# A change to a kernel

A Trainium2 kernel in Tile. Each change is traced through the code before it is run; then its result is given, and at the end why.

## The inputs

The reference program's inputs, by name, type and shape:

~~~text
x: float32 [2708, 128]
adj: float32 [2708, 2708]
L0_gnn_embed: float32 [128, 128]
L0_gnn_layer: float32 [256, 128]
L0_gnn_embed_bias: float32 [128]
L0_gnn_layer_bias: float32 [128]
L1_gnn_msg_w: float32 [128, 256]
L1_gnn_msg_b: float32 [128]
L1_gnn_upd_w: float32 [128, 256]
L1_gnn_upd_b: float32 [128]
L1_gnn_ln_w: float32 [128]
L1_gnn_ln_b: float32 [128]
L2_gnn_weights: float32 [128, 128]
L3_gnn_W_self: float32 [128, 128]
L3_gnn_W_neigh: float32 [128, 128]
~~~

## The kernel

This version passes the check below. Parts that the changes do not touch are left out, as marked.

~~~python
from contextlib import ExitStack
import concourse.bass as bass
import concourse.tile as tile
from concourse import mybir
from concourse.masks import make_identity
from concourse._compat import with_exitstack
F32 = mybir.dt.float32
F32R = mybir.dt.float32r
BF16 = mybir.dt.bfloat16
F16 = mybir.dt.float16
F8 = mybir.dt.float8e4
I32 = mybir.dt.int32
# ... lines 13 to 18 left out
P = 128
D = 128
BANK = 512
# ... lines 22 to 24 left out
LN_EPS = 1e-5
ROWS = 4
BLOCK = 4
# ... lines 28 to 36 left out
WIDE = 5
# ... lines 38 to 58 left out
):
    nc = tc.nc
    N = x_in.shape[0]
    T = -(-N // P)
    NP = T * P
    full = N // P
    rest = N - full * P
# ... lines 66 to 68 left out
    halves = [(0, N2), (N2, N)]
# ... lines 70 to 77 left out
    hT = state.tile([P, NP], F32, name="hT")
# ... lines 79 to 103 left out
    w2_w = load(w2, "w2_w")
# ... lines 105 to 109 left out
    ln_wr = load_row(ln_w, "ln_wr")
# ... lines 111 to 113 left out
    deg = state.tile([P, T], F32, name="deg")
# ... lines 115 to 189 left out
            ps = ps_one.tile([P, BANK], F32, tag="one", name=f"hTp{g}")
# ... lines 191 to 196 left out
            ps = ps_one.tile([P, BANK], F32, tag="one", name=f"nt{g}")
# ... lines 198 to 207 left out
    def part_d(s, sl):
        return s[:, sl].unsqueeze(2).to_broadcast([P, sl.stop - sl.start, D])
    def adj_times(pool, y, yT):
        accs = [
            ps_big.tile([P, HALF], F32, tag="big", name=f"acc{i}")
            for i in range(-(-len(cuts) // 3))
        ]
# ... lines 215 to 233 left out
        wide = st.enter_context(tc.tile_pool(name="wide0", bufs=1))
        stats.append(st.enter_context(tc.tile_pool(name="stats0", bufs=1)))
# ... lines 236 to 238 left out
        yT = wide.tile([P, NP], F32, name="yT0")
# ... lines 240 to 279 left out
        ps = ps_one.tile([P, BANK], F32, tag="one", name="nsq")
# ... lines 281 to 300 left out
    with ExitStack() as st:
        wide = st.enter_context(tc.tile_pool(name="wide1", bufs=1))
        stats.append(st.enter_context(tc.tile_pool(name="stats1", bufs=1)))
# ... lines 304 to 307 left out
            parts_p = st_m.enter_context(tc.tile_pool(name="parts", bufs=2))
            stage_p = st_m.enter_context(tc.tile_pool(name="stage", bufs=2))
            gelu_p = st_m.enter_context(tc.tile_pool(name="gelu", bufs=2))
            acc_p = st_m.enter_context(tc.tile_pool(name="accs", bufs=2))
# ... lines 312 to 317 left out
                    ps = ps_one.tile([P, BANK], F32, tag="one", name=f"sd{c0}{j}")
# ... lines 319 to 329 left out
                a = split.tile([P, N], F32, tag="row", name=f"row{t}")
                nc.sync.dma_start(out=a[:n, :], in_=adj[t * P : t * P + n, :])
                p3 = parts_p.tile([P, 3, N], BF16, tag="parts", name=f"parts{t}")
# ... lines 333 to 399 left out
    with ExitStack() as st:
        wide = st.enter_context(tc.tile_pool(name="wide2", bufs=1))
        stats.append(st.enter_context(tc.tile_pool(name="stats2", bufs=1)))
# ... lines 403 to 405 left out
        yT = wide.tile([P, NP], F32, name="yT2")
# ... lines 407 to 411 left out
            ps = ps_one.tile([P, BANK], F32, tag="one", name=f"yp{g}")
# ... lines 413 to 426 left out
        clipped = stat()
        nc.vector.tensor_scalar_max(clipped, deg, 1.0)
        rdeg = recip(clipped)
        def add_self(sl, ps):
            nc.vector.tensor_add(x[:, sl, :], x[:, sl, :], ps)
# ... lines 432 to 445 left out
def gnn_stack_kernel(ctx: ExitStack, tc: tile.TileContext, *args: bass.AP):
    nc = tc.nc
    N = args[0].shape[0]
# ... lines 449 to 476 left out
):
    nc = tc.nc
    N = x_in.shape[0]
    T = -(-N // P)
    NP = T * P
    full = N // P
    rest = N - full * P
    assert T <= 22
    blocks = [(t, min(t + BLOCK, T)) for t in range(0, T, BLOCK)]
    def rows(t):
# ... lines 487 to 492 left out
    state = ctx.enter_context(tc.tile_pool(name="state", bufs=1))
# ... lines 494 to 496 left out
    mask = state.tile([P, T, N], F8, name="mask")
    held = ExitStack()
    upper = held.enter_context(tc.tile_pool(name="upper", bufs=1))
    h = upper.tile([P, T, D], F32, name="h")
    hT_held = ExitStack()
    hT = hT_held.enter_context(tc.tile_pool(name="turned", bufs=1, side="right")).tile(
# ... lines 503 to 509 stand in the diff
    cut = [0, min(4, full), min(12, full), full]
    for g, (t0, t1) in enumerate(zip(cut, cut[1:])):
# ... lines 512 to 518 left out
    def load(src, name, queue, more=0):
# ... lines 520 to 554 left out
        base=0,
# ... lines 556 to 562 left out
        base=0,
# ... lines 564 to 570 left out
        base=0,
# ... lines 572 to 583 left out
    deg = state.tile([P, T], F32, name="deg")
    val = state.tile([P, T], F32, name="val")
# ... lines 586 to 594 left out
    def part_d(s, sl):
        return s[:, sl].unsqueeze(2).to_broadcast([P, sl.stop - sl.start, D])
    def row_of(r, n):
        return r.unsqueeze(1).to_broadcast([P, n, D])
    nb = len(blocks)
# ... lines 600 to 605 left out
    msg_w, msg_br, upd_w, upd_br, ln_wr, ln_br, w2_w, self_w, neigh_w = (
        const.tile([P, src.shape[0] // P, D] if len(src.shape) > 1 else [P, D], F32, name=name)
        for src, name in (
            (msg_wt, "msg_w"),
            (msg_b, "msg_br"),
            (upd_wt, "upd_w"),
# ... lines 612 to 622 left out
        for w, src in (
            (msg_w, msg_wt),
            (upd_w, upd_wt),
            (w2_w, w2),
            (self_w, w_self),
            (neigh_w, w_neigh),
        ):
            nc.gpsimd.dma_start(out=w, in_=src.rearrange("(a p) o -> p a o", p=P))
        for r, src in ((msg_br, msg_b), (upd_br, upd_b), (ln_wr, ln_w), (ln_br, ln_b)):
# ... lines 632 to 634 left out
    def root_of(a, r, q):
        nc.vector.tensor_scalar(
            r.bitcast(I32), a.bitcast(I32), -0.5, float(0x5F3759DF), op0=ALU.mult, op1=ALU.add
# ... lines 638 to 641 left out
        nc.vector.scalar_tensor_tensor(r, q, 5.0, r, op0=ALU.add, op1=ALU.mult)
        nc.vector.scalar_tensor_tensor(q, r, -(0.375**3) / 2, r, op0=ALU.mult, op1=ALU.mult)
# ... lines 644 to 653 stand in the diff
    stage_p = held.enter_context(tc.tile_pool(name="stage", bufs=3))
    with ExitStack() as st:
        words_p = st.enter_context(tc.tile_pool(name="words", bufs=2))
        left_p = st.enter_context(tc.tile_pool(name="left", bufs=2))
        wide = st.enter_context(tc.tile_pool(name="wide0", bufs=1))
        small = st.enter_context(tc.tile_pool(name="small", bufs=1))
        pair_p = st.enter_context(tc.tile_pool(name="pair", bufs=2))
# ... lines 661 to 664 left out
        own = h
        spare = tmp.rearrange("p t d -> p (t d)")
        yT = v.rearrange("p t d -> p (t d)")
# ... lines 668 to 737 left out
        def normal_tiles(sl, name, copy, after=None):
# ... lines 739 to 747 left out
            ps = ps_one.tile([P, BANK], F32, tag="one", name=f"hTp{name}")
# ... lines 749 to 753 left out
        def tiles_times(sl, aT, w, name, mirrored=False):
            n = sl.stop - sl.start
            ps = ps_one.tile([P, BANK], F32, tag="one", name=name)
# ... lines 757 to 767 left out
            ps = ps_one.tile([P, BANK], F32, tag="one", name=f"wt{name}")
# ... lines 769 to 824 left out
            pk = ps_two.tile([P, BANK], F32, tag="two", name=f"pk{b}")
# ... lines 826 to 840 left out
            ps = ps_one.tile([P, BANK], F32, tag="one", name=f"wp{b}")
# ... lines 842 to 846 left out
        def find_words(b, key, after=None):
# ... lines 848 to 947 left out
            real = small.tile([P, half, SLOTS], F32, tag="left", name=f"real{sl.start}")[:, :n, :]
# ... lines 949 to 990 left out
            po = ps_one.tile([P, BANK], F32, tag="one", name=f"po{sl.start}")
# ... lines 992 to 1006 left out
        def pack_edges(b, after=None):
            t0, t1 = blocks[b]
            n = t1 - t0
            px = ps_one.tile([P, BANK], F32, tag="one", name=f"ex{b}")
# ... lines 1011 to 1013 left out
                before = pair_p.tile([P, EDGES], F16, tag="before", name=f"before{t}")
# ... lines 1015 to 1070 left out
            return ps_one.tile([P, BANK], F32, tag="one", name=f"nsq{bs[0]}"), blocks[bs[0]][0]
        def begin_product(b):
            return ps_acc.tile([P, BANK], F32, tag="acc", name=f"acc{b}")
        def add_product(b, acc, ts, after=None):
            sl = cols(*blocks[b])
            w = sl.stop - sl.start
            for t in ts:
                for k in range(3):
# ... lines 1079 to 1085 stand in the diff
                        )
            return last
        def end_product(b, acc, sums):
            t0, t1 = blocks[b]
# ... lines 1090 to 1097 left out
            ps, first = sums
# ... lines 1099 to 1119 left out
            pd = ps_one.tile([P, BANK], F32, tag="one", name=f"nd{sl.start}")
# ... lines 1121 to 1145 left out
        def update(bs, copy, after):
            sl = slice(blocks[bs[0]][0], blocks[bs[-1]][1])
            f, ca, cb = node("f")[:, sl], node("ca"), node("cb")
            _, r, n = norm(node("sq")[:, sl], sl, "u")
            log_factor(node("nsq")[:, sl], f, sl)
            moebius(f, r, n, node("dot")[:, sl], y2_layer, ca[:, sl], cb[:, sl], sl)
            for b in bs:
                g = groups[b]
                n = g.stop - g.start
                for t in range(g.start, g.stop):
                    nc.vector.scalar_tensor_tensor(
                        x[:, t, :], own[:, t, :], ca[:, t : t + 1], x[:, t, :], op0=ALU.mult,
                        op1=ALU.add,
                    )
                for t in range(g.start, g.stop):
                    nc.vector.scalar_tensor_tensor(
                        x[:, t, :], layer_b, cb[:, t : t + 1], x[:, t, :], op0=ALU.mult,
                        op1=ALU.add,
                    )
                for t in range(g.start, g.stop):
                    nc.vector.bn_stats(bst[:, t, :], x[:, t, :])
            formed = normal_form(sl)
            for b in bs:
                g = groups[b]
                n = g.stop - g.start
                normal_tiles(g, f"m{b}", copy, after)
                ps = tiles_times(g, hT, msg_w[:, 1, :], f"d{b}", mirrored=True)
                d = v[:, g, :]
                nc.scalar.copy(d, ps)
                for table, end in ((d_early, first_half), (d_hbm, T)):
                    if g.stop <= end:
                        nc.sync.dma_start(
                            out=table[(end - g.stop) * P : (end - g.start) * P, :].rearrange(
                                "(t p) d -> p t d", p=P
                            ),
                            in_=d,
                        )
            return formed
# ... lines 1184 to 1188 left out
        for sl in (slice(0, cut[2]), slice(cut[2], T)):
# ... lines 1190 to 1201 left out
        for t0 in range(0, T, 3):
# ... lines 1203 to 1207 left out
            ps = ps_one.tile([P, BANK], F32, tag="one", name=f"u{t0}")
# ... lines 1209 to 1230 left out
        ca, cb, w1, w2_ = (node(name) for name in ("ca", "cb", "th", "kap"))
        _, r, n = norm(node("sq"), every, "u")
# ... lines 1233 to 1238 left out
        nc.vector.scalar_tensor_tensor(w1, w2_, y2_embed, w1, op0=ALU.mult, op1=ALU.add)
        log_factor(w1, f, every)
        nc.vector.tensor_mul(ca, ca, f)
        scaled = nc.vector.tensor_mul(cb, cb, f)
        for g in pieces[:3] if nb > 1 else ():
            read_piece(1, g)
        for g, sl in enumerate(groups):
# ... lines 1246 to 1252 left out
            left = left_p.tile([P, BLOCK, D], F32, tag="left", name=f"left{g}")
# ... lines 1254 to 1258 left out
        for g, sl in enumerate(groups):
# ... lines 1260 to 1262 left out
        halves = [slice(0, first_half), slice(first_half, T)]
# ... lines 1264 to 1324 left out
    def start_products(name):
        return [
            ps_acc.tile([P, BANK], F32, tag="acc", name=f"{name}{b}") for b in range(len(blocks))
        ]
    def group_times(sl, pairs, name):
        n = sl.stop - sl.start
        ps = ps_one.tile([P, BANK], F32, tag="one", name=name)
        for k, t in enumerate(range(sl.start, sl.stop)):
            for j, (aT, w) in enumerate(pairs):
                nc.tensor.matmul(
                    ps[:, k * D : (k + 1) * D],
                    aT[:, t * P : (t + 1) * P],
                    w,
                    start=(j == 0),
                    stop=(j == len(pairs) - 1),
                )
        return ps[:, : n * D].rearrange("p (n d) -> p n d", d=D)
    plan = []
# ... lines 1343 to 1349 stand in the diff
    def at_time(when, *steps, gap=0.0):
# ... lines 1351 to 1359 stand in the diff
            lambda: nc.vector.tensor_scalar(
                r.bitcast(I32), a.bitcast(I32), -0.5, float(0x5F3759DF), op0=ALU.mult, op1=ALU.add
# ... lines 1362 to 1369 left out
                q, r, -(0.375**3) / 2, r, op0=ALU.mult, op1=ALU.mult
            ),
# ... lines 1372 to 1377 stand in the diff
    def check_half(t, k, when):
        n = rows(t)
        c0, c1 = ((0, middle), (middle, N))[k]
        row = hT[:n, k * middle : k * middle + c1 - c0]
        eq = {}
        def fetch():
            nc.sync.dma_start(out=row, in_=adj[t * P : t * P + n, c0:c1])
        def equal():
            eq[0] = count_p.tile([P, middle], F8, tag="eq", name=f"eq{t}_{k}")
# ... lines 1387 to 1390 left out
        def add_up():
            nc.scalar.activation(
                eq[0][:n, : c1 - c0],
                eq[0][:n, : c1 - c0],
# ... lines 1395 to 1397 left out
            )
        at_time(when - 8.0, fetch)
# ... lines 1400 to 1406 stand in the diff
        of_tile = [{} for _ in range(T)]
        def prelude(g, when):
            sl = groups[g]
            n = sl.stop - sl.start
            box = {}
            def sources():
                box["s"] = group_times(sl, [(hT, msg_w[:, 0, :])], f"s{g}")
# ... lines 1414 to 1420 left out
            for k, t in enumerate(range(sl.start, sl.stop, 2)):
                two = slice(t, min(t + 2, sl.stop))
# ... lines 1423 to 1438 stand in the diff
            at_time(when + 4.0, own_rows)
            at_time(
                when + 5.5,
                lambda: nc.vector.tensor_add(tmp[:, sl, :], box["own"], row_of(upd_br, n)),
                lambda: nc.vector.tensor_add(x[:, sl, :], x[:, sl, :], row_of(ln_br, n)),
                gap=0.7,
# ... lines 1445 to 1453 left out
        def messages(t, pair_u, k, when):
# ... lines 1455 to 1458 left out
            def begin():
                g = gath_p.tile([P, HEAD - EARLY, D], F32, tag="g", name=f"g{t}")
                gather(g, head_c[:, t, :], n)
                gt = gath_p.tile([P, nq, D], F32, tag="gt", name=f"gt{t}")
                gather(gt, tail_c[:, t, :], P)
                box["g"], box["gt"] = g, gt
# ... lines 1465 to 1473 left out
            def edge_sources():
                ps = ps_one.tile([P, BANK], F32, tag="one", name=f"msg{t}")
                box["ps"] = ps
                for q in range(nq):
                    for k in range(3):
# ... lines 1479 to 1485 stand in the diff
            def add_early():
                nc.vector.tensor_add(
# ... lines 1488 to 1519 left out
            def with_own():
                u = pair_u()[0][:, k, :]
                nc.vector.scalar_tensor_tensor(
                    u, box["ps"][:, :D], val[:, t : t + 1], tmp[:, t, :], op0=ALU.mult,
                    op1=ALU.add,
                )
            def activate():
                u = pair_u()[0][:, k, :]
                nc.scalar.activation(u, u, AF.Gelu)
# ... lines 1529 to 1534 stand in the diff
                )
            at_time(when - 10.2, begin)
# ... lines 1537 to 1553 left out
        def update(t0, n, pair_u, when):
            sl = slice(t0, t0 + n)
            box = {}
            def begin(which):
                def step():
                    src, total = (
                        pair_u() if which == "u" else (x[:, sl, :], box["total"])
                    )
                    name = f"{which}{t0}"
                    for tag in ("nm", "ssq", "a", "r", "q"):
                        box[tag] = group_p.tile([P, n], F32, tag=tag, name=f"{tag}{name}")
                    nc.vector.tensor_scalar_mul(box["nm"], total, -1.0 / D)
                return step
            def squares(which):
                def step():
                    src = pair_u()[0] if which == "u" else x[:, sl, :]
                    for k in range(n):
                        junk = group_p.tile(
                            [P, D], F32, tag="junk", name=f"j{which}{t0}_{k}", bufs=1
                        )
                        nc.scalar.activation(
                            junk,
                            src[:, k, :],
                            AF.Square,
                            bias=box["nm"][:, k : k + 1],
                            accum_out=box["ssq"][:, k : k + 1],
                        )
                return step
            def root(when):
                def scaled():
                    nc.vector.tensor_scalar(
                        box["a"], box["ssq"], 1.0 / D, LN_EPS, op0=ALU.mult, op1=ALU.add
                    )
                def step(k):
                    return lambda: root_steps(box["a"], box["r"], box["q"])[k]()
                def offset():
                    nc.vector.tensor_mul(box["nm"], box["nm"], box["r"])
                at_time(when, scaled, *(step(k) for k in range(8)), offset, gap=0.2)
            def identity():
                u = pair_u()[0]
                for k in range(n):
                    nc.scalar.activation(
# ... lines 1596 to 1599 left out
                        scale=box["r"][:, k : k + 1],
# ... lines 1601 to 1604 left out
            def add_rows():
                u = pair_u()[0]
                box["total"] = group_p.tile([P, n], F32, tag="total", name=f"totx{t0}")
# ... lines 1608 to 1617 left out
            def relu():
                for k in range(n):
                    nc.scalar.activation(
                        h[:, t0 + k, :],
                        x[:, t0 + k, :],
                        AF.Relu,
# ... lines 1624 to 1633 stand in the diff
            at_time(when + 3.6, identity)
            at_time(when + 4.6, weights, add_rows, begin("x"), gap=0.4)
            at_time(when + 5.9, squares("x"))
# ... lines 1637 to 1647 stand in the diff
                    for b in range(len(blocks)):
# ... lines 1649 to 1655 stand in the diff
                        )
                at_time(when, step)
        accs = start_products("two")
        period = 8.75
        arrival = [t * period for t in range(T)]
        if rest:
            arrival[T - 1] = arrival[T - 2] + 6.25
# ... lines 1663 to 1714 stand in the diff
            ))
            widen(0)
# ... lines 1717 to 1747 stand in the diff
            for k in range(2):
# ... lines 1749 to 1763 stand in the diff
            my = box[b]
            def scaled():
                my["new"] = of_block("new", b)
                nc.vector.tensor_mul(my["new"], products[b], part_d(val, sl))
            def added():
                nc.vector.scalar_tensor_tensor(
                    x[:, sl, :], my["new"], 0.0, x[:, sl, :], op0=ALU.max, op1=ALU.add
# ... lines 1771 to 1778 stand in the diff
                far, ssq, nb, a, r = (my[tag] for tag in ("far", "ssq", "nb", "a", "r"))
                halves = my["halves"]
                (
                    lambda: nc.vector.tensor_sub(far, halves[:, :, 1], halves[:, :, 4]),
                    lambda: nc.vector.tensor_add(ssq, halves[:, :, 2], halves[:, :, 5]),
                    lambda: nc.vector.tensor_mul(far, far, far),
                    lambda: nc.vector.tensor_add(nb, halves[:, :, 1], halves[:, :, 4]),
# ... lines 1786 to 1792 left out
                    lambda: nc.vector.scalar_tensor_tensor(
                        nb, nb, -0.5, r, op0=ALU.mult, op1=ALU.mult
                    ),
                )[k]()
            def relu():
                my["h"] = of_block("h", b)
                for k, t in enumerate(range(sl.start, sl.stop)):
                    nc.scalar.activation(
# ... lines 1801 to 1822 stand in the diff
            n = sl.stop - sl.start
            ps = ps_one.tile([P, BANK], F32, tag="one", name=f"self{b}")
            for k in range(n):
                nc.tensor.matmul(
                    ps[:, k * D : (k + 1) * D],
                    box[b]["hT"][:, k * P : (k + 1) * P],
                    self_w[:, 0, :],
                    start=True,
                    stop=True,
                )
            box[b]["self"] = ps[:, : n * D].rearrange("p (n d) -> p n d", d=D)
        def add_self(b):
            sl = groups[b]
# ... lines 1836 to 1848 stand in the diff
                nc.sync.dma_start(
# ... lines 1850 to 1852 left out
            if rest and sl.stop == T:
                nc.sync.dma_start(out=out[full * P :, :], in_=x[:rest, full, :])
        def check(t, when):
# ... lines 1856 to 1865 stand in the diff
                    val[:n, t : t + 1],
                    None,
                    op0=ALU.is_equal,
                    op1=ALU.add,
# ... lines 1870 to 1931 stand in the diff
            at_time(
                end + 3.7 * b,
                lambda b=b: [add_pair(t, [b]) for t in range(late, T)],
# ... lines 1935 to 1938 left out
            )
# ... lines 1940 to 1945 stand in the diff
    ("adj", False),
# ... lines 1947 to 1961 left out
def kernel(**inputs):
# ... lines 1963 to 1969 left out
    for name, transposed in _INS:
# ... lines 1971 to 1974 left out
        args.append(nc.dram_tensor(full_name, a.shape, _mybir.dt.from_np(a.dtype), kind="ExternalInput").ap())
    args.append(
        nc.dram_tensor("out_0_dram", inputs["x"].shape, _mybir.dt.float32, kind="ExternalOutput").ap()
# ... lines 1978 to 1982 left out
~~~

## The check

Each version is built for the chip and then run in the instruction-level simulator with its race detector on. The run must end, and the outputs must be finite and agree with the reference within bounds. A version can fail by a data race, a semaphore race, a deadlock, NaN or inf, wrong values, a read of memory that it has not written, or a refusal by the build. The simulator fills memory that was never written with NaN and refuses most reads of bytes that still belong to an earlier tile. Tile gives a tile its slot at its first write; tiles of one tag take their slots in the order in which the code first writes them, while other ready work may be reordered; a deadlock over slots is found when the kernel is built. The race detector takes semaphore waits and drains, with what follows from them, as order. Queue order serves between TensorE's matmuls and transposes, except in the row-tile case below; on another engine it does not order a compute instruction's write after an earlier compute instruction's read, whatever the distance. It also counts as data races, when nothing orders them, two engines on one PSUM bank and 32-partition quadrant, reads included; two matmuls from different row tiles of one tiling mode into one bank and quadrant; and two Pool instructions in which different Q7 cores both read or both write the same 16 partitions, the cores being counted from each operand's start partition. A wait on an engine's compute instruction covers its earlier compute instructions. Most reads of SBUF or PSUM bytes last written under another tensor's name are refused, padding included.

## Change 1, to the kernel above

~~~diff
--- before.py
+++ after.py
@@ -503,7 +503,20 @@
         [P, NP], F32, name="hT"
     )
     tmp = upper.tile([P, T, D], F32, name="tmp")
-    parts = upper.tile([P, T, 3, D], BF16, name="parts")
+    parted = min(16, T)
+    parts_held = ExitStack()
+    parts_low = parts_held.enter_context(tc.tile_pool(name="parted", bufs=1, side="right")).tile(
+        [P, parted, 3, D], BF16, name="parts"
+    )
+    parts_high = upper.tile([P, max(1, T - parted), 3, D], BF16, name="partsh")
+    def part_of(t, k):
+        one = t if isinstance(t, slice) else slice(t, t + 1)
+        assert one.stop <= parted or one.start >= parted
+        p = parts_low if one.stop <= parted else parts_high
+        low = 0 if one.stop <= parted else parted
+        if isinstance(t, slice):
+            return p[:, t.start - low : t.stop - low, k, :]
+        return p[:, t - low, k, :]
     groups = [slice(t0, t1) for t0, t1 in blocks]
     if rest:
         nc.vector.memset(x[:, full, :], 0.0)
@@ -644,10 +657,10 @@
         nc.vector.tensor_mul(q, q, a)
         return nc.vector.scalar_tensor_tensor(r, q, 0.5625, r, op0=ALU.add, op1=ALU.mult)
     def split(src, sl, left):
-        nc.scalar.copy(parts[:, sl, 0, :], src[:, sl, :])
-        nc.vector.tensor_sub(left, src[:, sl, :], parts[:, sl, 0, :])
-        nc.scalar.copy(parts[:, sl, 1, :], left)
-        nc.vector.tensor_sub(parts[:, sl, 2, :], left, parts[:, sl, 1, :])
+        nc.scalar.copy(part_of(sl, 0), src[:, sl, :])
+        nc.vector.tensor_sub(left, src[:, sl, :], part_of(sl, 0))
+        nc.scalar.copy(part_of(sl, 1), left)
+        nc.vector.tensor_sub(part_of(sl, 2), left, part_of(sl, 1))
     unchecked = list(range(T))
     EACH = 4 * BANK // (EARLY * D)
     early_d = []
@@ -1079,7 +1092,7 @@
                     with queue_behind(after):
                         last = nc.tensor.matmul(
                             acc[:, :w],
-                            parts[:, t, k, :],
+                            part_of(t, k),
                             mask[:, t, sl],
                             start=(t == 0 and k == 0),
                             stop=(t == T - 1 and k == 2),
@@ -1343,7 +1356,7 @@
     late_hold = ExitStack()
     wide_one, wide_mask = [], {}
     def widen(t):
-        pool = wide_one[0] if t % WIDE == 0 else wide_one[1]
+        pool = wide_one[0] if t % WIDE < 2 else wide_one[1]
         m = pool.tile([P, N], F32R, tag=f"wm{t % WIDE}", name=f"wm{t}")
         nc.scalar.copy(m, mask[:, t, :])
         wide_mask[t] = m
@@ -1351,9 +1364,8 @@
         for k, step in enumerate(steps):
             plan.append((when + k * gap, len(plan), step))
     def carry_out():
-        with tc.manual_schedule():
-            for _, _, step in sorted(plan, key=lambda p: p[:2]):
-                step()
+        for _, _, step in sorted(plan, key=lambda p: p[:2]):
+            step()
         plan.clear()
     def root_steps(a, r, q):
         return [
@@ -1372,6 +1384,39 @@
             lambda: nc.vector.tensor_mul(q, q, a),
             lambda: nc.vector.scalar_tensor_tensor(r, q, 0.5625, r, op0=ALU.add, op1=ALU.mult),
         ]
+    def root_of_one(a, r, q, scaled):
+        return [
+            lambda: nc.vector.tensor_scalar(
+                r.bitcast(I32), a.bitcast(I32), -0.5, float(0x5F3759DF), op0=ALU.mult, op1=ALU.add
+            ),
+            lambda: nc.vector.tensor_scalar_mul(scaled, a, -(0.375**3) / 2),
+            lambda: nc.vector.scalar_tensor_tensor(q, r, a, r, op0=ALU.mult, op1=ALU.mult),
+            lambda: nc.vector.scalar_tensor_tensor(
+                q, q, -10.0 / 3, q, op0=ALU.add, op1=ALU.mult
+            ),
+            lambda: nc.vector.scalar_tensor_tensor(r, q, 5.0, r, op0=ALU.add, op1=ALU.mult),
+            lambda: nc.vector.scalar_tensor_tensor(q, r, scaled, r, op0=ALU.mult, op1=ALU.mult),
+            lambda: nc.vector.scalar_tensor_tensor(r, q, 0.5625, r, op0=ALU.add, op1=ALU.mult),
+        ]
+    def form_of_one(rows_of, my, pool_of, name):
+        def begin():
+            pool = pool_of()
+            my["halves"] = pool.tile([P, 6], F32, tag="h1", name=f"h{name}")
+            my["mv"] = pool.tile([P, 2], F32, tag="mv1", name=f"mv{name}")
+            for tag in ("a", "r", "q", "sc", "nb"):
+                my[tag] = pool.tile([P, 1], F32, tag=f"{tag}1", name=f"{tag}{name}")
+            nc.vector.bn_stats(my["halves"], rows_of())
+        def root(k):
+            return lambda: root_of_one(my["a"], my["r"], my["q"], my["sc"])[k]()
+        return [
+            begin,
+            lambda: nc.vector.bn_aggr(my["mv"], my["halves"]),
+            lambda: nc.vector.tensor_scalar_add(my["a"], my["mv"][:, 1:2], LN_EPS),
+            *(root(k) for k in range(7)),
+            lambda: nc.vector.scalar_tensor_tensor(
+                my["nb"], my["mv"][:, 0:1], -1.0, my["r"], op0=ALU.mult, op1=ALU.mult
+            ),
+        ]
     count_p = held.enter_context(tc.tile_pool(name="count", bufs=2))
     middle = -(-N // 2)
     middle += middle % 2
@@ -1400,7 +1445,10 @@
         at_time(when, equal)
         at_time(when + 1.2, add_up)
     group_p = held.enter_context(tc.tile_pool(name="group", bufs=3))
-    with ExitStack() as st_m:
+    planned = ExitStack()
+    planned.enter_context(tc.manual_schedule())
+    st_m = ExitStack()
+    if True:
         hot_p = st_m.enter_context(tc.tile_pool(name="hot", bufs=3))
         gath_p = st_m.enter_context(tc.tile_pool(name="gath", bufs=4))
         small = st_m.enter_context(tc.tile_pool(name="small1", bufs=2))
@@ -1423,16 +1471,16 @@
                 def first_part(two=two, t=t):
                     left = group_p.tile([P, 2, D], F32, tag="left", name=f"lefts{t}", bufs=2)
                     box[t] = left[:, : two.stop - two.start, :]
-                    nc.scalar.copy(parts[:, two, 0, :], v[:, two, :])
+                    nc.scalar.copy(part_of(two, 0), v[:, two, :])
                 at_time(
                     when + 2.3 + 0.5 * k,
                     first_part,
                     lambda two=two, t=t: nc.vector.tensor_sub(
-                        box[t], v[:, two, :], parts[:, two, 0, :]
+                        box[t], v[:, two, :], part_of(two, 0)
                     ),
-                    lambda two=two, t=t: nc.scalar.copy(parts[:, two, 1, :], box[t]),
+                    lambda two=two, t=t: nc.scalar.copy(part_of(two, 1), box[t]),
                     lambda two=two, t=t: nc.vector.tensor_sub(
-                        parts[:, two, 2, :], box[t], parts[:, two, 1, :]
+                        part_of(two, 2), box[t], part_of(two, 1)
                     ),
                     gap=0.6,
                 )
@@ -1479,7 +1527,7 @@
                         nc.tensor.matmul(
                             ps[:, q * D : (q + 1) * D],
                             r_all[:, t, q * P : (q + 1) * P],
-                            parts[:, t, k, :],
+                            part_of(t, k),
                             start=(k == 0),
                             stop=(k == 2),
                         )
@@ -1529,6 +1577,9 @@
             def with_old():
                 u, total = pair_u()
                 u = u[:, k, :]
+                if total is None:
+                    nc.vector.tensor_add(u, u, h[:, t, :])
+                    return
                 nc.vector.scalar_tensor_tensor(
                     u, u, 1.0, h[:, t, :], op0=ALU.mult, op1=ALU.add,
                     accum_out=total[:, k : k + 1],
@@ -1624,10 +1675,10 @@
                         bias=box["nm"][:, k : k + 1],
                         scale=box["r"][:, k : k + 1],
                     )
-                nc.scalar.copy(parts[:, sl, 0, :], h[:, sl, :])
+                nc.scalar.copy(part_of(sl, 0), h[:, sl, :])
             def second():
                 box["left"] = group_p.tile([P, n, D], F32, tag="left", name=f"leftx{t0}", bufs=2)
-                nc.vector.tensor_sub(box["left"], h[:, sl, :], parts[:, sl, 0, :])
+                nc.vector.tensor_sub(box["left"], h[:, sl, :], part_of(sl, 0))
             at_time(when, begin("u"))
             at_time(when + 0.2, squares("u"))
             root(when + 1.5)
@@ -1637,11 +1688,38 @@
             root(when + 7.2)
             at_time(when + 9.3, relu)
             at_time(when + 10.6, second)
-            at_time(when + 11.1, lambda: nc.scalar.copy(parts[:, sl, 1, :], box["left"]))
+            at_time(when + 11.1, lambda: nc.scalar.copy(part_of(sl, 1), box["left"]))
             at_time(
                 when + 11.6,
-                lambda: nc.vector.tensor_sub(parts[:, sl, 2, :], box["left"], parts[:, sl, 1, :]),
-            )
+                lambda: nc.vector.tensor_sub(part_of(sl, 2), box["left"], part_of(sl, 1)),
+            )
+        def update_one(t, pair_u, when):
+            my, mine = {}, {}
+            def own():
+                return pair_u()[0][:, 0, :]
+            def scaled(src, dst, box):
+                nc.vector.tensor_scalar(
+                    dst, src, box["r"], box["nb"], op0=ALU.mult, op1=ALU.add
+                )
+            def positive(k):
+                nc.vector.tensor_scalar_max(part_of(t, k), own(), 0.0)
+            def left():
+                nc.vector.scalar_tensor_tensor(
+                    own(), own(), 0.0, part_of(t, 0), op0=ALU.max, op1=ALU.subtract
+                )
+            steps = [
+                *form_of_one(own, my, lambda: group_p, f"u{t}"),
+                lambda: scaled(own(), own(), my),
+                lambda: nc.vector.tensor_mul(own(), own(), ln_wr),
+                lambda: nc.vector.tensor_add(x[:, t, :], x[:, t, :], own()),
+                *form_of_one(lambda: x[:, t, :], mine, lambda: group_p, f"x{t}"),
+                lambda: scaled(x[:, t, :], own(), mine),
+                lambda: positive(0),
+                left,
+                lambda: nc.vector.tensor_copy(part_of(t, 1), own()),
+                lambda: nc.vector.tensor_sub(part_of(t, 2), own(), part_of(t, 1)),
+            ]
+            at_time(when, *steps, gap=0.2)
         def share(t, whens):
             for k, when in enumerate(whens):
                 def step(k=k):
@@ -1649,7 +1727,7 @@
                         sl = cols(*blocks[b])
                         nc.tensor.matmul(
                             accs[b][:, : sl.stop - sl.start],
-                            parts[:, t, k, :],
+                            part_of(t, k),
                             mask[:, t, sl],
                             start=(t == 0 and k == 0),
                             stop=False,
@@ -1663,52 +1741,71 @@
         for g in range(len(groups)):
             prelude(g, -14.0 + 6.5 * g if g < 3 else arrival[2 * g - 5] + 3.0)
         last_pair = 2 * ((T - 1) // 2)
+        singles = max(0, last_pair - 2)
         checked = 0
         for t0 in range(0, T, 2):
             n = min(2, T - t0)
             base = arrival[t0]
-            box = {}
-            def pair_u(box=box, t0=t0, n=n):
-                if not box:
-                    box["u"] = small.tile([P, n, D], F32, tag="u", name=f"u{t0}")
-                    box["total"] = group_p.tile([P, n], F32, tag="total", name=f"totu{t0}")
-                return box["u"], box["total"]
-            for k in range(n):
-                messages(t0 + k, pair_u, k, arrival[t0 + k])
-            update(t0, n, pair_u, arrival[t0 + n - 1] + 4.5)
-            if t0 >= 4:
+            if t0 >= singles:
+                for t in range(t0, t0 + n):
+                    box = {}
+                    def one_u(box=box, t=t):
+                        if not box:
+                            box["u"] = small.tile([P, 1, D], F32, tag="u", name=f"u{t}")
+                        return box["u"], None
+                    messages(t, one_u, 0, arrival[t])
+                    update_one(t, one_u, arrival[t] + 4.5)
+            else:
+                box = {}
+                def pair_u(box=box, t0=t0, n=n):
+                    if not box:
+                        box["u"] = small.tile([P, n, D], F32, tag="u", name=f"u{t0}")
+                        box["total"] = group_p.tile([P, n], F32, tag="total", name=f"totu{t0}")
+                    return box["u"], box["total"]
+                for k in range(n):
+                    messages(t0 + k, pair_u, k, arrival[t0 + k])
+                update(t0, n, pair_u, arrival[t0 + n - 1] + 4.5)
+            if 4 <= t0 < singles:
                 share(t0 - 3, [base + 2.2, base + 4.0, base + 5.3])
-            if t0 >= 2:
                 share(t0 - 2, [base + 10.9, base + 12.3, base + 13.6])
-            if 8 <= t0 < last_pair - 2:
-                for when in (1.2, 9.8):
+            elif 0 < t0 < singles:
+                share(t0 - 2, [base + 10.9, base + 12.3, base + 13.6])
+            if 6 <= t0 < last_pair:
+                for when in (1.2, 9.8) if t0 > 6 else (9.8,):
                     for k in range(2):
                         check_half(checked, k, base + when + 0.9 * k)
                     checked += 1
         unchecked = list(range(checked, T))
-        share(last_pair - 1, [arrival[T - 1] + 7.7 + 1.3 * k for k in range(3)])
-        ended = arrival[T - 1] + 4.5 + 12.0
+        assert T == 22 and rest
+        base = arrival[singles]
+        share(singles - 3, [base + 2.2, base + 4.0, base + 5.3])
+        share(singles - 2, [base + 8.1, base + 10.7, base + 12.1])
+        share(singles - 1, [base + 13.0, base + 14.7, base + 15.8])
+        base = arrival[last_pair]
+        share(singles, [base + 0.2, base + 1.8, base + 3.5])
+        share(singles + 1, [base + 4.4, base + 6.5, base + 8.0])
+        ended = arrival[T - 1] + 10.7
+        share(last_pair, [base + 10.8, base + 12.1, base + 13.4])
         yT = v.rearrange("p t d -> p (t d)")
         products = {}
         def last_share(b):
             sl = cols(*blocks[b])
             for k in range(3):
-                for t in range(last_pair, T):
-                    nc.tensor.matmul(
-                        accs[b][:, : sl.stop - sl.start],
-                        parts[:, t, k, :],
-                        mask[:, t, sl],
-                        start=False,
-                        stop=(t == T - 1 and k == 2),
-                    )
-        def take_two(b):
+                nc.tensor.matmul(
+                    accs[b][:, : sl.stop - sl.start],
+                    part_of(T - 1, k),
+                    mask[:, T - 1, sl],
+                    start=False,
+                    stop=(k == 2),
+                )
+        def take_two(b, c0=0, c1=BLOCK * P):
             sl = cols(*blocks[b])
-            (nc.scalar.copy if b < 5 else nc.vector.tensor_copy)(
-                yT[:, sl], accs[b][:, : sl.stop - sl.start]
-            )
+            c1 = min(c1, sl.stop - sl.start)
+            nc.scalar.copy(yT[:, sl.start + c0 : sl.start + c1], accs[b][:, c0:c1])
         def times_two(b):
             products[b] = group_times(groups[b], [(yT, w2_w[:, 0, :])], f"w2_{b}")
         def begin_wide():
+            parts_held.close()
             hT_held.close()
             wide_one.append(late_hold.enter_context(
                 tc.tile_pool(name="wideone", bufs=1, side="right", reuse_waits="tile")
@@ -1717,31 +1814,39 @@
         if NP > N:
             at_time(ended - 8.0, lambda: nc.vector.memset(yT[:, N:], 0.0))
         at_time(arrival[last_pair] + 4.3, begin_wide)
-        starts = [0.0, 1.3, 3.6, 6.0, 7.3, 8.6]
-        for b in range(len(blocks)):
-            at_time(ended + starts[b], lambda b=b: last_share(b))
-            at_time(
-                ended + (starts[b] + 1.35 if b < 5 else 10.0),
-                lambda b=b: take_two(b),
-            )
-        at_time(ended + 2.5, lambda: times_two(0))
-        at_time(ended + 4.9, lambda: times_two(1))
-        carry_out()
-    held.close()
-    with ExitStack() as st:
+        at_time(arrival[T - 1] + 4.2, lambda: widen(1))
+        for b, when in enumerate((0.0, 0.7, 1.4, 2.9, 3.6, 5.2)):
+            at_time(ended + when, lambda b=b: last_share(b))
+        at_time(ended + 1.3, lambda: take_two(0, 0, P), lambda: take_two(0, P), gap=0.3)
+        for b, when in enumerate((2.2, 2.9, 3.7, 4.4, 5.95), 1):
+            at_time(ended + when, lambda b=b: take_two(b))
+        at_time(ended + 2.0, lambda: times_two(0))
+        at_time(ended + 4.2, lambda: times_two(1))
+    st = ExitStack()
+    made = {}
+    def turn():
+        st_m.close()
+        held.close()
         def pool(name, bufs):
-            return st.enter_context(tc.tile_pool(name=name, bufs=bufs, reuse_waits="tile"))
-        group_p = pool("group2", 2)
-        block_p = pool("block2", 2)
+            made[name] = st.enter_context(
+                tc.tile_pool(name=name, bufs=bufs, reuse_waits="tile")
+            )
+            return made[name]
+        pool("group2", 2)
+        pool("block2", 2)
         wide = pool("wide2", 1)
-        eq_p = pool("eq", 1)
-        rows_p = pool("rows", 2)
+        pool("eq", 1)
+        pool("rows", 2)
         wide_one.append(pool("widemask", 1))
-        pair = wide.tile([P, T, 2, D], F32R, name="pair")
-        rdeg, clipped, wrong, some = (
-            wide.tile([P, T], F32, name=name) for name in ("rdeg", "clipped", "wrong", "some")
-        )
-        accs = start_products("three")
+        made["pair"] = wide.tile([P, T, 2, D], F32R, name="pair")
+        for name in ("rdeg", "clipped", "wrong", "some"):
+            made[name] = wide.tile([P, T], F32, name=name)
+    at_time(ended + 0.05, turn)
+    shift = ended
+    if True:
+        def at_time(when, *steps, gap=0.0):
+            for k, step in enumerate(steps):
+                plan.append((shift + when + k * gap, len(plan), step))
         box = [{} for _ in groups]
         late = max(1, T - WIDE)
         def add_pair(t, which=None):
@@ -1749,15 +1854,15 @@
                 for b in range(len(blocks)) if which is None else which:
                     sl = cols(*blocks[b])
                     nc.tensor.matmul(
-                        accs[b][:, : sl.stop - sl.start],
-                        pair[:, t, k, :],
+                        three[b][:, : sl.stop - sl.start],
+                        made["pair"][:, t, k, :],
                         wide_mask[t][:, sl],
                         start=(t == 0 and k == 0),
                         stop=(t == T - 1 and k == 1),
                     )
         def of_block(name, b):
             n = groups[b].stop - groups[b].start
-            return block_p.tile([P, BLOCK, D], F32, tag=name, name=f"{name}{b}")[:, :n, :]
+            return made["block2"].tile([P, BLOCK, D], F32, tag=name, name=f"{name}{b}")[:, :n, :]
         def layer_two(b, when):
             sl = groups[b]
             n = sl.stop - sl.start
@@ -1771,8 +1876,8 @@
                 )
             def statistics():
                 for tag in ("far", "ssq", "nb", "a", "r", "q"):
-                    my[tag] = group_p.tile([P, n], F32, tag=tag, name=f"{tag}three{b}")
-                my["halves"] = group_p.tile([P, n, 6], F32, tag="halves", name=f"halves{b}")
+                    my[tag] = made["group2"].tile([P, n], F32, tag=tag, name=f"{tag}three{b}")
+                my["halves"] = made["group2"].tile([P, n, 6], F32, tag="halves", name=f"halves{b}")
                 for k, t in enumerate(range(sl.start, sl.stop)):
                     nc.vector.bn_stats(my["halves"][:, k, :], x[:, t, :])
             def form(k):
@@ -1801,22 +1906,59 @@
                         my["h"][:, k, :], x[:, t, :], AF.Relu, bias=my["nb"][:, k : k + 1],
                         scale=my["r"][:, k : k + 1],
                     )
-                nc.scalar.copy(pair[:, sl, 0, :], my["h"])
+                nc.scalar.copy(made["pair"][:, sl, 0, :], my["h"])
             def remainder():
                 nc.vector.tensor_sub(
-                    pair[:, sl, 1, :], my["h"], pair[:, sl, 0, :].bitcast(F32)
-                )
+                    made["pair"][:, sl, 1, :], my["h"], made["pair"][:, sl, 0, :].bitcast(F32)
+                )
+            if b == 0:
+                singly(when)
+                return
             at_time(when, scaled, added, statistics, gap=0.7)
             at_time(when + 2.4, *(lambda k=k: form(k) for k in range(15)), gap=0.2)
             at_time(when + 5.5, relu)
             at_time(when + 7.8, remainder)
+        def singly(whens):
+            box[0]["h"] = None
+            for t, when in enumerate(whens):
+                one_of(t, {}, when)
+        def one_of(t, my, when):
+            def scaled():
+                if box[0]["h"] is None:
+                    box[0]["h"], box[0]["new"] = of_block("h", 0), of_block("new", 0)
+                nc.vector.tensor_scalar(
+                    box[0]["new"][:, t, :], products[0][:, t, :], val[:, t : t + 1], 0.0,
+                    op0=ALU.mult, op1=ALU.max,
+                )
+            def relu():
+                nc.scalar.activation(
+                    box[0]["h"][:, t, :], x[:, t, :], AF.Relu, bias=my["nb"], scale=my["r"]
+                )
+            def remainder():
+                nc.vector.tensor_sub(
+                    made["pair"][:, t, 1, :],
+                    box[0]["h"][:, t, :],
+                    made["pair"][:, t, 0, :].bitcast(F32),
+                )
+            at_time(
+                when,
+                scaled,
+                lambda: nc.vector.tensor_add(x[:, t, :], x[:, t, :], box[0]["new"][:, t, :]),
+                *form_of_one(lambda: x[:, t, :], my, lambda: made["group2"], f"l{t}"),
+                gap=0.2,
+            )
+            at_time(when + 2.7, relu)
+            at_time(
+                when + 3.2, lambda: nc.scalar.copy(made["pair"][:, t, 0, :], box[0]["h"][:, t, :])
+            )
+            at_time(when + 3.5, remainder)
         def transposed(b):
             sl = groups[b]
             n = sl.stop - sl.start
             ps = ps_one.tile([P, BANK], F32, tag="one", name=f"hT3p{b}")
             for k in range(n):
                 nc.tensor.transpose(ps[:, k * P : (k + 1) * P], box[b]["h"][:, k, :], ident)
-            box[b]["hT"] = block_p.tile([P, BANK], F32, tag="hT", name=f"hT3_{b}")
+            box[b]["hT"] = made["block2"].tile([P, BANK], F32, tag="hT", name=f"hT3_{b}")
             nc.scalar.copy(box[b]["hT"][:, : n * P], ps[:, : n * P])
         def times_self(b):
             sl = groups[b]
@@ -1836,13 +1978,13 @@
             nc.vector.tensor_add(x[:, sl, :], x[:, sl, :], box[b]["self"])
         def take_three(b):
             sl = cols(*blocks[b])
-            nc.scalar.copy(yT[:, sl], accs[b][:, : sl.stop - sl.start])
+            nc.scalar.copy(yT[:, sl], three[b][:, : sl.stop - sl.start])
         def times_neigh(b):
             box[b]["neigh"] = group_times(groups[b], [(yT, neigh_w[:, 0, :])], f"neigh{b}")
         def layer_three(b):
             sl = groups[b]
             new = of_block("new", b)
-            nc.vector.tensor_mul(new, box[b]["neigh"], part_d(rdeg, sl))
+            nc.vector.tensor_mul(new, box[b]["neigh"], part_d(made["rdeg"], sl))
             nc.vector.tensor_add(x[:, sl, :], x[:, sl, :], new)
             e = min(sl.stop, full)
             if e > sl.start:
@@ -1856,10 +1998,10 @@
             n = rows(t)
             my = {}
             def fetch():
-                my["row"] = rows_p.tile([P, N], F32, tag="row", name=f"row{t}")
+                my["row"] = made["rows"].tile([P, N], F32, tag="row", name=f"row{t}")
                 nc.sync.dma_start(out=my["row"][:n, :], in_=adj[t * P : t * P + n, :])
             def equal():
-                eq = eq_p.tile([P, N], F8, tag="eq", name=f"eq{t}")
+                eq = made["eq"].tile([P, N], F8, tag="eq", name=f"eq{t}")
                 nc.vector.tensor_scalar(
                     eq[:n, :],
                     my["row"][:n, :],
@@ -1870,62 +2012,67 @@
                     accum_out=same[:n, t, 0:1],
                     saturate=False,
                 )
-            at_time(when - 15.0, fetch)
+            at_time(max(when - 15.0, 0.5), fetch)
             at_time(when, equal)
         def inverse():
+            rdeg, clipped = made["rdeg"], made["clipped"]
             nc.vector.tensor_mul(clipped, deg, val)
             nc.vector.tensor_scalar_max(clipped, clipped, 1.0)
             nc.vector.reciprocal(rdeg, clipped)
             nc.vector.tensor_mul(rdeg, rdeg, val)
-            nc.vector.tensor_scalar_min(some, deg, 1.0)
+            nc.vector.tensor_scalar_min(made["some"], deg, 1.0)
         def judge():
+            wrong = made["wrong"]
             nc.vector.tensor_add(same[:, :, 0], same[:, :, 0], same[:, :, 1])
             nc.vector.tensor_sub(wrong, same[:, :, 0], deg)
-            nc.vector.tensor_mul(wrong, wrong, some)
+            nc.vector.tensor_mul(wrong, wrong, made["some"])
             nc.vector.tensor_mul(wrong, wrong, wrong)
             nc.vector.tensor_add(bad, bad, wrong)
-            total = wide.tile([P, 1], F32, name="total")
+            total = made["wide2"].tile([P, 1], F32, name="total")
             nc.vector.tensor_reduce(total, bad, AX.X, ALU.add)
             ps = ps_one.tile([P, BANK], F32, tag="one", name="flagp")
             nc.tensor.matmul(ps[:1, :1], total, ones_col, start=True, stop=True)
             nc.vector.tensor_scalar(flag, ps[:1, :1], 0.0, None, op0=ALU.not_equal)
-        first, each, step = 11.7, 14.0, 2.95
+        first, each, step = 8.0, 14.0, 2.95
+        three = []
         def began(t):
             return first + each * (t // BLOCK) + step * (t % BLOCK)
+        def times_w2(b):
+            products[b] = group_times(groups[b], [(yT, w2_w[:, 0, :])], f"w2_{b}")
+        assert len(blocks) == 6
         nb3 = len(blocks)
-        for b in range(nb3):
-            begun = began(BLOCK * max(b - 2, 0))
-            if b >= 2:
-                at_time(
-                    begun + step,
-                    lambda b=b: products.__setitem__(
-                        b, group_times(groups[b], [(yT, w2_w[:, 0, :])], f"w2_{b}")
-                    ),
-                )
-            layer_two(b, 3.7 if b == 0 else 9.15 if b == 1 else begun + step + 1.15)
+        layer_two(0, [2.2, 4.9, 7.6, 10.3])
+        layer_two(1, 13.4)
+        layer_two(2, 20.5)
+        at_time(began(0) + step, lambda: times_w2(2))
+        at_time(began(2) + step - 0.05, lambda: transposed(0))
+        at_time(began(4) + 0.05, lambda: times_self(0), lambda: add_self(0), gap=1.2)
+        for b in (1, 2, 3):
+            begun = began(BLOCK * b)
+            at_time(begun + step - 0.05, lambda b=b: transposed(b))
+            at_time(begun + 2 * step - 0.05, lambda b=b: times_w2(b + 2))
             at_time(
-                10.9 if b == 0 else first + 2 * step + 0.05 if b == 1 else begun + 4 * step + 0.05,
-                lambda b=b: transposed(b),
-            )
+                begun + 3 * step - 0.05, lambda b=b: times_self(b), lambda b=b: add_self(b), gap=1.1
+            )
+            layer_two(b + 2, begun + 10.0)
+        at_time(began(12) + 11.0, lambda: transposed(4))
+        at_time(began(16) + 0.05, lambda: times_self(4), lambda: add_self(4), gap=1.2)
+        at_time(began(16) + step - 0.05, lambda: transposed(5))
+        at_time(began(16) + step + 2.6, lambda: times_self(5), lambda: add_self(5), gap=1.2)
+        at_time(first + 18.0, inverse)
+        for t in range(2, T):
             at_time(
-                first + step + 0.1 if b == 0 else first + 3 * step + 0.05 if b == 1
-                else begun + each + 2 * step + 0.05,
-                lambda b=b: times_self(b),
-                lambda b=b: add_self(b),
-                gap=1.2,
-            )
-        at_time(first + 7.0, inverse)
-        for t in range(1, T):
-            at_time(
-                3.2 if t == 1 else 5.9 if t == 2 else 11.6 + 2.5 * (t - 3) if t < WIDE
-                else began(t - WIDE) + step + 0.1,
+                (6.6, 11.3, 14.4, 21.5)[t - 2] if t <= WIDE
+                else max(began(t - WIDE) + step + 0.1, 21.6 + 2.5 * (t - WIDE)),
                 lambda t=t: widen(t),
             )
+        at_time(6.35, lambda: three.extend(start_products("three")))
         for t in range(late):
-            at_time(began(t), lambda t=t: add_pair(t))
-        for k, t in enumerate(unchecked):
-            check(t, began(BLOCK * (k // 3)) + (7.0, 9.4, 12.6)[k % 3] if k < 9 else
-                  began(12) + 7.0 + 3.2 * (k - 9))
+            at_time(began(t) if t else 6.4, lambda t=t: add_pair(t))
+        spaces = (26.4, 29.4, 38.5, 41.5, 51.5, 54.5, 57.5, 64.0, 67.0)
+        assert len(unchecked) == len(spaces)
+        for t, when in zip(unchecked, spaces):
+            check(t, when)
         end = began(late) + 0.3
         at_time(end + 3.0, judge)
         for b in range(nb3):
@@ -1940,6 +2087,8 @@
             at_time(end + 3.7 * b + 2.6 + 1.5, lambda b=b: times_neigh(b))
             at_time(end + 3.7 * b + 2.6 + 2.8, lambda b=b: layer_three(b))
         carry_out()
+    planned.close()
+    st.close()
     late_hold.close()
 _INS = [
     ("x", False),
~~~

### Trace

1. The hunks, in order.
- `parts` becomes `parts_low` [P,16,3,D] bf16 in the new right-side pool "parted" and `parts_high` [P,6,3,D] in `upper`. `part_of` selects between them.
- `split`, `add_product`, `prelude`, `edge_sources`, `update` and `share` index through `part_of`.
- `widen`: tags `wm0` and `wm1` now both come from `wide_one[0]`.
- `carry_out` loses its own `manual_schedule`. One is opened in `planned`, and both phases form one plan.
- New VectorE chains: `root_of_one`, `form_of_one`, `update_one`; `one_of` also, but with its `relu` and copy on ScalarE.
- Tiles from `singles` on are updated singly. `share`, `check_half`, `last_share` and `take_two` are retimed, with PSUM tags "acc" and "one".
- `begin_wide` closes `parts_held` and `hT_held`. `turn` closes `st_m` and `held` and opens the last pools.
- `three` holds the third accumulators, and the last phase is retimed.

2. Constants. `assert T == 22 and rest` gives `last_pair` = 20 and `singles` = 18. With period 8.75, arrival[18..21] = 157.5, 166.25, 175, 181.25, and `ended` = 191.95. `begin_wide` runs at 179.3, `widen(1)` at 185.45 and `turn` at 192.0.

3. `part_of`. Groups start at 0, 4, …, 16, 20 and pairs start at even tiles, so no slice straddles 16. Tile 21 maps to index 5 of 6, which is in range.

4. Does anything touch `parts_low` or `hT` after 179.3? `share(singles - 3, …)` is tile 15 and ends at 162.8, and `update(14)` ends at 131.25+4.5+11.6 = 147.35. `check_half` uses `hT` as staging under `if 6 <= t0 < last_pair`, last at 157.5+9.8+0.9 = 168.2. The last prelude (g=5) starts at arrival[5]+3 = 46.75. Every access precedes the close. `parts_held` opened after `hT_held` and closes first, which keeps stack order on the right side.

5. Right-side space. `hT` is 2816×4 = 11264 B and `parts_low` is 16×3×128×2 = 12288 B, so 23552 B are freed. Two masks of N×4 B with N < 2816 need under 22528 B and fit. `widen` writes the whole of `m` before any read under that name. The pool carries `reuse_waits="tile"`, so the write waits on the earlier tenants.

6. Share coverage. t0=2 shares tile 0 with `start=(t == 0 and k == 0)`. t0=4..16 share t0−3 and t0−2, which is tiles 1..14. Explicit calls cover 15..20, and `last_share` covers 21 with `stop=(k == 2)`. Each tile appears once.
 Order against the writers:
 - `update(16)` starts at 153.25 and writes parts at 162.55, 164.35, 164.85. Tile 16 is read at 165.6 and later, tile 17 at 170.5 and later.
 - `update_one` has 11+3+11+5 = 30 steps, with parts 0, 1, 2 at +5.2, +5.6, +5.8.
 - Tile 18 is done at 167.8 and read at 175.2. Tile 19 is done at 176.55 and read at 179.4.
 - Tile 20 is done at 185.3 and read at 185.8. Tile 21 is done at 191.55 and read at 191.95.
 Every read follows its write.

7. Check count. t0=6 adds 1 and t0=8..18 add 2 each, so `checked` = 13. `unchecked` has 9 entries against 9 `spaces`, and the assert holds. The first late fetch is at 26.4−15 = 11.4, after `turn`. `inverse` at 26.0 writes `some` before `judge`.

8. Values in `root_of_one`. Step 2 gives q = (r·a)·r, and step 5 gives (r·scaled)·r = −c·a·r², which equals the old pair `(r·−c)·r` then `q·a`. The middle steps of `root_steps` are left out. The constants close on their own: (q−10/3)q+5 = (8/3)(15/8 − 5q/4 + 3q²/8), so r′ = (8/3)r. Then r′(0.5625 − (0.375³/2)·a·r′²) = r(1.5 − 0.5·a·r²), the Newton step. `nb` = −mean·r matches. Both pointer scalars of `scaled` are fp32, so they share a dtype, as the Trainium skill, "DVE: scalar operands, raw-bit mode, write accounting and state across instructions", requires of two pointer scalars in one instruction.

9. `update_one` no longer writes `h[:, t, :]` for tiles 18..21. `with_old` reads the old `h` before the update, and later printed code uses `box[b]["h"]` and closes `upper`. The split holds: part0 = bf16(max(u,0)), `left` = max(u,0) − part0, then parts 1 and 2. `one_of` computes max(p·val, 0) and adds it to x, as `scaled` and `added` did. The bodies of `identity`, `weights` and `add_rows` are partly left out.

10. `turn` in mid-plan. The last use of `small` and `group_p` is at 191.55, and `count_p` ends at 169.4. Later lines still use `upper`: `last_share(1..5)` at 192.65 to 197.15 reads `part_of(T - 1, k)`, which lies in `parts_high = upper.tile(...)`. `held.close()` at 192.0 has closed `upper` by then. In the passing version every `last_share` came before `held.close()`, so this is new.
 Two outcomes follow. The builder may release a tile after all its accessors and make `reuse_waits="tile"` wait for that release. Otherwise the close ends the tile, and the later matmul is refused or races with a new tenant. The Trainium skill does not say which.
 The first new writes are the `group2` statistics and `block2` at 194.15, then `pair[:, 0]` at 197.35. Overlap with `parts_high` depends on layout. `upper` holds `h` (11264 B), `tmp` (11264 B) and then `partsh`, whose tile 21 lies about 26.4 KB in. Tiles that get slots before 197.15 are the small statistics, `h0` and `new0` of 2 KB each, all inside pools laid from the bottom. `group2` plus `block2` (3 tags × 2 × 2 KB) end near 13 KB, so they fall short of that offset. `pair` spans it but is first written at 197.35, after the last read at 197.15.
 `yT` views `v`, whose allocation is left out. `take_three` used it after `held.close()` already.

11. PSUM "acc" slots. `three` is created at 6.35 and first written at 6.4. The last `take_two(5)` is at 5.95 and the last `last_share` at 5.2, so all six "two" tiles are fully read beforehand. `take_two(0, 0, P)` and `take_two(0, P)` cover columns 0..512, both on ScalarE.

12. Tag "one", whose `bufs` is left out. `products[0]` (2.0) lives to 10.3, `products[1]` (4.2) to 13.4, `products[2]` (10.95) to 20.5, and `transposed(0)` comes at 16.8. At most two are live at each allocation: at 10.95 only `products[1]` remains. For b=1 the order is 24.9, 27.85 (`products[3]`, read at 32.0) and 30.8, which is two live again. The old plan also held two.

13. Mask slots, WIDE = 5, `late` = 17. `widen(2..5)` come at 6.6, 11.3, 14.4 and 21.5, before `add_pair(2..5)` at 13.9, 16.85, 22.0 and 24.95. `widen(6)` at 24.1 follows `add_pair(1)` at 10.95 and precedes 27.9. `widen(21)` at 67.05 follows `add_pair(16)` at 64.0, and `end` = 67.25.
 `pair` writers: tile 0 is done at 5.7 (read 6.4) and tile 3 at 13.8 (read 16.85). Block 1 is done at 21.2 (read 22.0), block 3 at 39.8, block 5 at 67.8. `add_pair(t, [0])` for tiles 17..21 is issued at `end` = 67.25.

14. That last pair of numbers conflicts, so it is recomputed. `layer_two(b + 2, begun + 10.0)` for b=3 has begun = began(12) = 8+42 = 50, so `when` = 60.0. `relu` is at 65.5 and `remainder` at 67.8. began(17) = 8+56+2.95 = 66.95, so `end` = 67.25. The printed step `end + 3.7 * b` with b=0 traces `add_pair(20, [0])` and `add_pair(21, [0])` at 67.25, reading `pair[:, 20:22, 1, :]` before `remainder` writes it at 67.8. Dependencies follow trace order, so the matmul reads bytes never written under the name `pair`. `transposed(5)` at 66.9 follows `relu` and is sound.

15. Forecast. The read of step 14 occurs on every schedule and rests on printed lines. The use of `parts_high` after `held.close()` comes earlier but depends on builder behaviour and might be refused. The unwritten read of `pair[:, 20:22, 1, :]` is the expected failure.

Verdict before the run: it reads memory that it has not written, or goes out of bounds (chance of passing: 7 in 100).

### Result

The version read memory that it had not written, or went out of bounds.

~~~text
RuntimeError: Attempt to read data for sbuf tensor pair_5192 (id: 595) accessed memory that's potentially conflicting with
  - r_all_133 (line 605, id: 39)
~~~

## Trying a fix

Step 14 found it: `pair_5192` is `pair`, and the refused bytes, last written as `r_all_133`, fit the slice `pair[:, 20:22, 1, :]`, read at 67.25 and written at 67.8. A repair must put `end` behind `remainder`; moving `end` leaves the other blocks' order alone.

~~~diff
--- before.py
+++ after.py
@@ -2074,5 +2074,5 @@
         for t, when in zip(unchecked, spaces):
             check(t, when)
-        end = began(late) + 0.3
+        end = began(late) + 1.0
         at_time(end + 3.0, judge)
         for b in range(nb3):
~~~

`end` becomes 67.95, so block 5's `remainder` at 67.8 is traced before `add_pair(20, [0])`, and the matmul waits for it. Steps tied to `end` move together; `judge`, at 70.95, now follows `add_self(5)` at 70.75, so fewer tiles of tag "one" are live. No count or space total changes. The remaining risk is `parts_high` read after `held.close()`: the failed run need not have cleared it of a race. Chance of passing: 77 in 100.

The patched version passed the check.

The run confirms the placement: `end` at 67.95 follows `remainder` at 67.8, so the read waits for the write. It cures the fault, though not run on a chip. `end` moves back by 0.7 in the plan, and the margin is 0.15; only the order counts, since the traced read then waits. Starting block 5 earlier than `begun + 10.0` was another place; that line serves blocks 3 to 5. The read of `parts_high` after `held.close()` passes the check unchanged.

## Why change 1 failed

The rule comes from the code: `carry_out` traces the steps sorted by time, and a read waits only for writes traced before it.

In the passing kernel, block 5 started at began(12) + `step` + 1.15 = 57.8, so `remainder` came at 65.6, before `end` = 70.65 + 0.3 = 70.95. The retiming moved `end` earlier by 3.7, to 67.25, and `remainder` later by 2.2, to 67.8. Together that is 5.9, more than the 5.35 that lay between the two.

By the code, a chip would be harmed too: the matmul adds stale SBUF bytes into `three[0]` (not run).

The trace in hindsight. The forecast was right, and step 14 decided it by the real cause; 60.0, 65.5, 67.8 and 67.25 all recount.

Step 12's count of two holds, and later blocks repeat it: `products[4]` is allocated at 41.85 and read at 46.0, and `times_self(2)` at 44.8 is the second. Whether two fit rests on `bufs`, which is left out.

Step 10 guessed the pool layout ("lies about 26.4 KB in", "end near 13 KB"). The danger that it names, reading `parts_high` after `held.close()`, stands unchanged in the patched version, so the check accepts it. It also dates the `group2` statistics to 194.15; `begin` in `form_of_one` is the third step of `one_of`, at 194.55, and of the tiles listed there only `new0` is written at 194.15. Steps 8 and 9 rested partly on left-out lines; the patched version keeps what they describe.

To carry over. When a plan sorted by time is retimed, recompute for every block the time of the writes that each read needs (`when` plus its offset) and check that the read of those bytes comes later in the plan, including reads scheduled by lines that the change left alone.
